# A change to a kernel

A Trainium2 kernel in raw Bass. Each change is traced through the code before it is run; then its result is given, and at the end why.

## The inputs

From the reference program:

~~~python
kernel_name = 'mk_gnn_preln_d4_gnn_r32_c58b31'
~~~

The reference program's inputs, by name, type and shape:

~~~text
x: float32 [50000, 128]
src: int32 [25000]
dst: int32 [25000]
edge_type_9: int32 [25000]
L0_gnn_W_msg: float32 [128, 128]
L0_gnn_b_msg: float32 [128]
L0_gnn_edge_embed: float32 [9, 128]
L0_gnn_W_ih: float32 [384, 128]
L0_gnn_W_hh: float32 [384, 128]
L0_gnn_b_ih: float32 [384]
L0_gnn_b_hh: float32 [384]
L1_gnn_W: float32 [128, 128]
L1_gnn_virtual_node: float32 [1, 128]
L2_gnn_coeffs_t: float32 [3]
L2_gnn_lin_weight: float32 [3, 128, 128]
L2_gnn_lin_bias: float32 [3, 128]
L2_gnn_att_src: float32 [3, 1, 4, 32]
L2_gnn_att_dst: float32 [3, 1, 4, 32]
L3_gnn_W1_l: float32 [128, 128]
L3_gnn_b1: float32 [128]
L3_gnn_W1_r: float32 [128, 128]
L3_gnn_W2_l: float32 [128, 128]
L3_gnn_b2: float32 [128]
L3_gnn_W2_r: float32 [128, 128]
~~~

## The kernel

This version passes the check below. Parts that the changes do not touch are left out, as marked.

~~~python
import concourse.bass as bass
from concourse import mybir
from concourse.alu_op_type import AluOpType as ALU
from contextlib import ExitStack
F32 = mybir.dt.float32
I32 = mybir.dt.int32
BF16 = mybir.dt.bfloat16
ACT = mybir.ActivationFunctionType
AX_X = mybir.AxisListType.X
P = 128
D = 128
NODES = 50000
EDGES = 25000
TILES = 400
NODES_PAD = P * TILES
REAL_P = NODES // TILES
GROUP = 4
GROUPS = TILES // GROUP
COLS = -(-EDGES // P)
EDGES_PAD = P * COLS
RING = 14
# ... lines 22 to 24 left out
WIDE = 144
SLOTS = WIDE - D
SPLIT = 3
STACK = 2 * SPLIT * SLOTS
HEADS = 4
HD = D // HEADS
XT_W = D + 2 * HEADS
# ... lines 32 to 41 left out
def due(value):
    return not isinstance(value, int) or value > 0
# ... lines 44 to 53 left out
    def sb(self, name, shape, dt=F32):
        return self.stack.enter_context(self.nc.sbuf_tensor(name, shape, dt))
# ... lines 56 to 62 left out
        self.stack.push(lambda kind, *_: self.clear() if kind is None else None)
        return self.stack.enter_context(self.nc.Block())
    def clear(self):
        with self.nc.Block() as block:
            @block.gpsimd
            def _(pool):
                for s in self.sems:
                    pool.sem_clear(s)
def stepper(eng, sem):
    count = [0]
    def step(ins):
        count[0] += 1
        ins.then_inc(sem, 1)
        eng.wait_ge(sem, count[0])
    return step
def earlier(K, **added):
    at = dict(K["counts"])
    for name, count in added.items():
        K["counts"][name] += count
    return at
def rows_by_group(table, width):
    return table.rearrange("(p j) d -> p (j d)", p=P)
def setup(nc, A, K):
    with ExitStack() as st:
        c = Ctx(nc, st)
        cur = c.sb("cur", [P, COLS]); prv = c.sb("prv", [P, COLS]); nxt = c.sb("nxt", [P, COLS])
        cur_i = c.sb("cur_i", [P, COLS], I32); prv_i = c.sb("prv_i", [P, COLS], I32)
        nxt_i = c.sb("nxt_i", [P, COLS], I32); typ_i = c.sb("typ_i", [P, COLS], I32)
        typ = c.sb("typ", [P, COLS]); is_end = c.sb("is_end", [P, COLS]); tmp = c.sb("tmp", [P, COLS])
        iota = c.sb("iota16", [P, 16]); tri = c.sb("tri", [P, P]); tri_t = c.sb("tri_t", [P, P])
        cur_bc = c.sb("cur_bc", [P, 2, P]); small = c.sb("small", [P, 8])
        lw = c.sb("lw", [P, 3, D]); lwt = c.sb("lwt", [P, 3, D]); w2 = c.sb("w2", [P, D])
# ... lines 95 to 101 stand in the diff
        pt = c.ps("pt", [P, 512]); pu = c.ps("pu", [P, 512]); pk = c.ps("pk", [P, 8])
        pw = c.ps("pw", [P, 512]); pe_ = c.ps("pe", [P, 512])
        head = c.sb("head_cols", [P, COLS]); one = c.sb("one_cols", [P, COLS]); count = c.sb("edge_count", [P, COLS])
        deg = c.sb("edge_deg", [P, COLS]); spare = c.sb("spare_rows", [P, COLS])
        s_ld = c.sem("setup_loaded"); s_z = c.sem("zero_ready"); s_cm = c.sem("carry_mask_ready")
        s_cc = c.sem("carry_count_ready"); s_v = c.sem("setup_vector"); s_pe = c.sem("setup_tensor"); s_bc = c.sem("setup_ready")
        s_em = c.sem("setup_emb_ready"); s_gw = c.sem("setup_gru_weights")
        block = c.phase()
        loads = [
            (cur_i, A["dst"][1:1 + EDGES_PAD].rearrange("(p c) -> p c", p=P)),
            (prv_i, A["dst"][0:EDGES_PAD].rearrange("(p c) -> p c", p=P)),
            (nxt_i, A["dst"][2:2 + EDGES_PAD].rearrange("(p c) -> p c", p=P)),
            (K["src_idx"], A["src"].rearrange("(p c) -> p c", p=P)),
            (typ_i, A["etype"].rearrange("(p c) -> p c", p=P)),
# ... lines 116 to 122 stand in the diff
            (spare, A["spare"]),
        ]
        @block.sync
        def _(sp):
            for t, src in loads:
                sp.dma_start(t[:], src).then_inc(s_ld, 16)
            sp.wait_ge(s_z, 1)
            for k in range(TILES * WIDE // CLEAR):
                sp.dma_start(rows_by_group(K["ag_wide"], WIDE)[:, k * CLEAR:(k + 1) * CLEAR],
                             K["zero"][:]).then_inc(K["wide_cleared"], 16)
        @block.vector
        def _(v):
            step = stepper(v, s_v)
            v.memset(K["zero"][:], 0.0).then_inc(s_z, 1)
            step(v.memset(K["ones"][:], 1.0))
            step(v.memset(K["eps"][:], EPS))
            step(v.memset(one[:], 1.0))
            v.wait_ge(s_ld, 16 * len(loads))
            for f, i in ((cur, cur_i), (prv, prv_i), (nxt, nxt_i), (typ, typ_i)):
                step(v.tensor_copy(f[:], i[:]))
            step(v.tensor_tensor(K["same"][:], prv[:], cur[:], ALU.is_equal))
            step(v.tensor_tensor(tmp[:], nxt[:], cur[:], ALU.is_equal))
            step(v.tensor_scalar(is_end[:], tmp[:], -1.0, 1.0, ALU.mult, ALU.add))
            step(v.tensor_scalar(tmp[:], cur[:], -SKIP, None, ALU.add))
            step(v.tensor_tensor(tmp[:], tmp[:], is_end[:], ALU.mult))
            step(v.tensor_scalar(K["dst_idx"][:], tmp[:], SKIP, None, ALU.add))
            step(v.tensor_copy(K["dst_row"][:], cur_i[:]))
            step(v.tensor_scalar(head[:], cur[:], cur[:, 0:1], K["same"][:, 0:1], ALU.is_equal, ALU.mult))
            step(v.tensor_tensor(K["head_end"][:], head[:], is_end[:], ALU.mult))
            step(v.tensor_reduce(small[:, 1:2], K["head_end"][:], AX_X, ALU.max))
            step(v.tensor_tensor(is_end[:], is_end[:], K["valid"][:], ALU.mult))
            step(v.tensor_tensor(cur[:], cur[:], spare[:], ALU.subtract))
            step(v.tensor_tensor(tmp[:], cur[:], is_end[:], ALU.mult))
            step(v.tensor_tensor(K["add_idx"][:], tmp[:], spare[:], ALU.add))
            step(v.tensor_tensor(is_end[:], is_end[:], K["head_end"][:], ALU.subtract))
            step(v.tensor_scalar(is_end[:], is_end[:], 0.0, None, ALU.max))
            step(v.tensor_tensor(tmp[:], cur[:], is_end[:], ALU.mult))
            step(v.tensor_tensor(K["add_idx_whole"][:], tmp[:], spare[:], ALU.add))
            step(v.tensor_tensor(small[:, 7:8], small[:, 1:2], K["valid"][:, 0:1], ALU.mult))
            step(v.tensor_tensor(small[:, 7:8], small[:, 7:8], cur[:, 0:1], ALU.mult))
            step(v.tensor_tensor(K["head_add_idx"][:], small[:, 7:8], spare[:, 0:1], ALU.add))
            step(v.tensor_tensor(cur[:], cur[:], spare[:], ALU.add))
            step(v.tensor_tensor_scan(count[:], K["same"][:], one[:], 0.0, ALU.mult, ALU.add))
            step(v.tensor_scalar(small[:, 2:3], cur[:, 0:1], -SKIP, None, ALU.add))
            step(v.tensor_tensor(small[:, 3:4], small[:, 1:2], small[:, 2:3], ALU.mult))
            step(v.tensor_scalar(K["head_idx"][:], small[:, 3:4], SKIP, None, ALU.add))
            step(v.tensor_scalar(typ[:], typ[:], 0.0, float(TYPES - 1), ALU.max, ALU.min))
            step(v.tensor_tensor(K["onehot"][:], typ[:].unsqueeze(2).to_broadcast([P, COLS, 16]),
                                 iota[:].unsqueeze(1).to_broadcast([P, COLS, 16]), ALU.is_equal))
            step(v.tensor_copy(cur_bc[:, 0, :], cur[:, 0:1].to_broadcast([P, P])))
            step(v.tensor_copy(cur_bc[:, 1, :], cur[:, COLS - 1:COLS].to_broadcast([P, P])))
            for o, w in ((w2[:], lw), (K["w_cat"][:, 0:D], lwt), (acol[:], cols)):
                step(v.tensor_scalar(o, w[:, 0, :], coef[:, 0:1], None, ALU.mult))
                for b in (1, 2):
                    step(v.scalar_tensor_tensor(o, w[:, b, :], coef[:, b:b + 1], o, ALU.mult, ALU.add))
            step(v.tensor_copy(ab[:, 0:D], K["ident"][:]))
            step(v.tensor_scalar(ab[:, D:D + HEADS], blk[:], acol[:, 0:1], None, ALU.mult))
            step(v.tensor_scalar(ab[:, D + HEADS:XT_W], blk[:], acol[:, 1:2], None, ALU.mult))
            step(v.tensor_copy(bias_bc[:], acol[:, 2:3].to_broadcast([P, P])))
            v.tensor_scalar(emb[:], emb[:], bm[:, 0:1], None, ALU.add).then_inc(s_em, 1)
            step(v.tensor_tensor(K["b_rz"][:], bb[:, 0, 0:2], bb[:, 1, 0:2], ALU.add))
            step(v.tensor_copy(K["b_n"][:], bb[:, :, 2]))
            v.tensor_copy(small[:, 4:5], small[:, 3:4]).then_inc(s_bc, 1)
            v.wait_ge(s_pe, 1)
            step(v.scalar_tensor_tensor(K["carry_qp"][:], pt[:, 0:P], cur[:, COLS - 1:COLS], tri[:],
                                        ALU.is_equal, ALU.mult))
            v.tensor_copy(small[:, 5:6], count[:, COLS - 1:COLS]).then_inc(s_cm, 1)
# ... lines 190 to 208 stand in the diff
            step(v.reciprocal(K["inv_edge"][:], deg[:]))
            step(v.tensor_tensor(tmp[:], K["inv_edge"][:], K["head_end"][:], ALU.mult))
            step(v.tensor_reduce(K["inv_head"][:], tmp[:], AX_X, ALU.max))
        @block.tensor
        def _(pe):
            pe.wait_ge(s_bc, 1)
            pe.transpose(pt[:, 0:P], cur_bc[:, 0, :], K["ident"][:])
            pe.transpose(pt[:, P:2 * P], cur_bc[:, 1, :], K["ident"][:])
            pe.matmul(pu[:, 0:2 * HEADS], w2[:], ab[:, D:XT_W], start=True, stop=True)
            pe.matmul(pu[:, 2 * HEADS:2 * HEADS + XT_W], bias_bc[:], ab[:],
                      start=True, stop=True).then_inc(s_pe, 1)
            pe.wait_ge(s_em, 1)
            pe.matmul(pw[:, 0:3 * D], w_msg[:], w_ih[:], start=True, stop=True)
            pe.matmul(pe_[0:STACK, 0:3 * D], emb[:], w_ih[:], start=True, stop=True).then_inc(s_gw, 1)
            pe.wait_ge(s_cm, 1)
            pe.matmul(pk[:, 0:1], K["carry_qp"][:], small[:, 5:6], start=True, stop=True).then_inc(s_cc, 1)
def edge_pass(nc, K, tag, table, sums, width, norm, node_stream=None, mean=False, into=False):
    onehot = width > D
    at = earlier(K, gathered=16 * STEPS, scattered=16 * STEPS, fix_rows=0 if into else 16, fix_written=16)
    g0, sc0 = at["gathered"], at["scattered"]
    with ExitStack() as st:
        c = Ctx(nc, st)
        n = lambda s: f"{tag}_{s}"
        gi = c.sb(n("gather_idx"), [P, RING], I32)
        si = c.sb(n("scatter_idx"), [P, RING], I32)
        g = c.sb(n("rows"), [P, RING, D])
        h = c.sb(n("norm_rows"), [P, RING, D]) if norm else g
        run = c.sb(n("run"), [P, RING, width])
        res = c.sb(n("mean"), [P, RING, width]) if mean else run
        s_res = c.sem(n("mean_done")) if mean else None
        s_hot = c.sem(n("counts_done")) if onehot else None
        bs = c.sb(n("bn"), [P, RING, 6]); mv = c.sb(n("mean_var"), [P, RING, 2])
        sd = c.sb(n("std"), [P, RING]); rs = c.sb(n("rstd"), [P, RING]); nm = c.sb(n("shift"), [P, RING])
        fix = c.sb(n("fix"), [P, width]); fixed = c.sb(n("fixed"), [P, width])
        carry = c.ps(n("carry"), [P, width])
# ... lines 244 to 252 left out
        if stream:
            PER = 7
            REST = GROUPS - STEPS * PER
# ... lines 256 to 270 left out
        if stream:
            @block.sync
            def _(sp):
                rows = rows_by_group(table, D)
                def load(i, m):
# ... lines 276 to 281 left out
                    sp.dma_start(nx[:, m, :], rows[:, bass.ds(q * (GROUP * D), GROUP * D)]).then_inc(s_nx[m], 16)
# ... lines 283 to 363 left out
        def _(v):
# ... lines 365 to 384 left out
            def body(i):
                for half in (0, 1):
# ... lines 387 to 407 left out
                    for k in range(a, a + HALF):
# ... lines 409 to 421 left out
                        if onehot:
                            if due(col):
                                v.wait_ge(s_hot, col)
                            v.scalar_tensor_tensor(run[:, k, D:width], prev[:, D:width], same,
# ... lines 426 to 442 left out
            if node_stream == "colsum":
                v.wait_ge(s_np, GROUPS)
# ... lines 445 to 456 left out
        if norm:
            @block.scalar
            def _(act):
                reg = act.alloc_register(n("act_count"))
                def node_group(i, m):
# ... lines 462 to 465 left out
                    act.copy(nr[:, m, :], K["node_rn"][:, bass.ds(q * (2 * GROUP), 2 * GROUP)]).then_inc(s_nr, 1)
                    act.wait_ge(s_nx[m], i * 16 + 16)
                    act.wait_ge(s_nr, q + 1)
                    for j in range(GROUP):
                        ins = act.activation(nh[:, m, j * D:(j + 1) * D], nx[:, m, j * D:(j + 1) * D], ACT.Relu,
                                             bias=nr[:, m, 2 * j + 1:2 * j + 2], scale=nr[:, m, 2 * j:2 * j + 1])
                        ins.then_inc(s_nh, 1)
                def body(i):
                    for half in (0, 1):
# ... lines 475 to 479 left out
                        act.activation(sd[:, a:a + HALF], mv[:, a:a + HALF, 1], ACT.Sqrt,
                                       bias=K["eps"][:, 0:1]).then_inc(s_sd, 1)
# ... lines 482 to 485 left out
                        for k in range(a, a + HALF):
# ... lines 487 to 490 left out
                            act.activation(h[:, k, :], g[:, k, :], ACT.Relu, bias=nm[:, k:k + 1],
# ... lines 492 to 522 left out
def finish_stats(nc, K, tag):
    with ExitStack() as st:
# ... lines 525 to 531 left out
        def _(act):
            act.activation(sd[:], mv[:, :, 1], ACT.Sqrt, bias=K["eps"][:, 0:1]).then_inc(s_sd, 1)
# ... lines 534 to 539 left out
def gru_nodes(nc, K, x_in, x_out):
    with ExitStack() as st:
# ... lines 542 to 545 left out
        aT = c.sb("gru_aT", [P, 2, GROUP * D]); cT = c.sb("gru_cT", [STACK, 2, GROUP * D], BF16)
        cb = c.sb("gru_counts", [P, 2, GROUP, STACK], BF16); ident_b = c.sb("gru_ident", [P, P], BF16)
# ... lines 548 to 554 left out
        pC = c.ps("gru_pC", [STACK, GROUP * D], BF16)
# ... lines 556 to 574 left out
        def _(sp):
# ... lines 576 to 595 left out
            looped(sp, body, GROUPS // GROUP)
            for q in range(GROUPS - 3, GROUPS):
                store(q, q % GROUP)
            for k in range(GROUP):
                sp.wait_ge(s_o[k], 16 * (GROUPS // GROUP))
            sp.wait_ge(s_clr, 16 * GROUPS)
        @block.gpsimd
        def _(pool):
# ... lines 604 to 621 left out
            def mix(q, b):
                pool.wait_ge(s_n, q + 1)
                pool.tensor_tensor(d[:, b, :], hT[:, b, :], nn[:, b, :], ALU.subtract).then_inc(s_d, 1)
# ... lines 625 to 635 left out
            looped(pool, body, GROUPS // GROUP)
            mix(GROUPS - 2, 0)
            mix(GROUPS - 1, 1)
        @block.scalar
        def _(act):
            def gates(q, b):
                act.wait_ge(s_gr, q + 1)
                act.activation(r[:, b, :], pR[:], ACT.Sigmoid, bias=K["b_rz"][:, 0:1]).then_inc(s_r, 1)
# ... lines 644 to 646 left out
                act.activation(nn[:, b, :], u[:, b, :], ACT.Tanh, bias=K["b_n"][:, 0:1]).then_inc(s_n, 1)
# ... lines 648 to 650 left out
                act.activation(z[:, b, :], pZ[:], ACT.Sigmoid, bias=K["b_rz"][:, 1:2]).then_inc(s_z, 1)
            def copies(q, b):
# ... lines 653 to 655 left out
                act.activation(aT[:, b, :], pB[:], ACT.Identity).then_inc(s_aT, 1)
# ... lines 657 to 666 left out
            looped(act, body, GROUPS // GROUP)
            gates(GROUPS - 1, 1)
        @block.vector
        def _(v):
# ... lines 671 to 673 left out
            def split(i, q, k):
                counts = ag[:, k, :, D:WIDE].unsqueeze(2).to_broadcast([P, GROUP, SPLIT, SLOTS])
                high, low = (cb[:, k % 2, :, a:a + STACK // 2].rearrange("p j (n t) -> p j n t", t=SLOTS)
                             for a in (0, STACK // 2))
# ... lines 678 to 682 left out
                v.tensor_tensor(low, counts, high, ALU.subtract).then_inc(s_lo, 1)
# ... lines 684 to 693 left out
            def add(i, q, k, stored):
                v.wait_ge(s_to, q + 1)
                if due(stored):
                    v.wait_ge(s_o[k], stored)
# ... lines 698 to 734 left out
            looped(v, body, GROUPS // GROUP, peel=2)
            new(GROUPS - 2, 0)
            add(0, GROUPS - 2, GROUP - 2, (GROUPS // GROUP - 1) * 16)
            n_input(GROUPS - 1, 1)
            stats(GROUPS - 2, GROUP - 2)
            new(GROUPS - 1, 1)
            add(0, GROUPS - 1, GROUP - 1, (GROUPS // GROUP - 1) * 16)
            stats(GROUPS - 1, GROUP - 1)
        @block.tensor
        def _(pe):
# ... lines 745 to 766 left out
            def gates(q, b, more=True):
# ... lines 768 to 770 left out
                for p, g, parts, done, free in ((pR, 0, "hic", s_gr, s_r), (pH, 2, "h", s_gh, s_t),
# ... lines 772 to 774 left out
                    for part in parts:
                        w, rhs = {"h": (K["w_hh"], hT), "i": (K["w_in"], aT), "c": (K["emb_in"], cT)}[part]
                        ins = pe.matmul(p[:], w[:, g * D:(g + 1) * D], rhs[:, b, :],
                                        start=(part == parts[0]), stop=(part == parts[-1]))
# ... lines 779 to 799 left out
            looped(pe, body, GROUPS // GROUP)
            gates(GROUPS - 1, 1, more=False)
            back(GROUPS - 1, 1)
def gin_nodes(nc, K, x_in, x_out):
    with ExitStack() as st:
# ... lines 805 to 811 left out
        h2 = c.sb("gin_h2", [P, 2, W]); h2T = c.sb("gin_h2T", [P, 2, W])
        xt = c.sb("gin_xt", [P, GROUP, GROUP, XT_W]); ad = c.sb("gin_ad", [P, GROUP, GROUP, HEADS])
        pA = [c.ps(f"gin_pA{b}", [P, W]) for b in range(2)]; pB = [c.ps(f"gin_pB{b}", [P, W]) for b in range(2)]
        pC = [c.ps(f"gin_pC{b}", [P, W]) for b in range(2)]; pD = [c.ps(f"gin_pD{b}", [P, 2, XT_W]) for b in range(2)]
        s_x = [c.sem(f"gin_x_in{k}") for k in range(GROUP)]; s_a = [c.sem(f"gin_sum_in{k}") for k in range(GROUP)]
        s_o = [c.sem(f"gin_x_out{k}") for k in range(GROUP)]; s_xs = [c.sem(f"gin_xt_out{k}") for k in range(GROUP)]
        s_as = [c.sem(f"gin_ad_out{k}") for k in range(GROUP)]
# ... lines 819 to 822 left out
        s_h2T = c.sem("gin_h2T_done"); s_md = c.sem("gin_xt_product"); s_xt = c.sem("gin_xt_done"); s_ad = c.sem("gin_ad_done")
        block = c.phase()
        xr, ar, xw = rows_by_group(x_in, D), rows_by_group(K["ag"], D), rows_by_group(x_out, D)
        xtw, adw = rows_by_group(K["xt"], XT_W), rows_by_group(K["ad"], HEADS)
        N = GROUPS // GROUP
        @block.sync
        def _(sp):
# ... lines 830 to 836 left out
            looped(sp, body, N)
            for k in range(GROUP):
                sp.wait_ge(s_o[k], 16 * N)
                sp.wait_ge(s_xs[k], 16 * N)
                sp.wait_ge(s_as[k], 16 * N)
        @block.gpsimd
        def _(pool):
# ... lines 844 to 861 left out
            def normalise_new(q, k):
                b = k % 2
                n1 = held(pool, reg, q + 1)
                pool.wait_ge(s_k, 1)
                pool.wait_ge(s_nm, n1)
                if due(q - 1):
                    n2 = held(pool, reg, q - 1)
                    pool.wait_ge(s_k, 1)
                    pool.wait_ge(s_tc, n2)
                for j in range(GROUP):
                    ins = pool.tensor_scalar(h2[:, b, j * D:(j + 1) * D], xo[:, k, j * D:(j + 1) * D],
                                             rs[:, b, j:j + 1], nm[:, b, j:j + 1], ALU.mult, ALU.add)
                ins.then_inc(s_h2, 1)
            def body(i):
                for k in range(GROUP):
                    q = i * GROUP + k
                    normalise(i, q, k)
                    if due(q - 1):
                        normalise_new(q - 2, (k - 2) % GROUP)
            looped(pool, body, N)
            normalise_new(GROUPS - 2, GROUP - 2)
            normalise_new(GROUPS - 1, GROUP - 1)
        @block.scalar
        def _(act):
            def turned(q, b):
                act.wait_ge(s_ta, q + 1)
                act.activation(tT[:, b, :], pA[b][:], ACT.Identity, bias=K["v_col"][:, 0:1]).then_inc(s_tT, 1)
            def deviation(q, b):
                act.wait_ge(s_mv, q + 1)
                if due(q - 1):
                    act.wait_ge(s_rs, q - 1)
                act.activation(sd[:, b, :], mv[:, b, :, 1], ACT.Sqrt, bias=K["eps"][:, 0:1]).then_inc(s_sd, 1)
# ... lines 894 to 899 stand in the diff
            def store_xt(q, k):
                act.wait_ge(s_ad, q + 1)
                act.dma_start(xtw[:, bass.ds(q * (GROUP * XT_W), GROUP * XT_W)].rearrange("p (j w) -> p j w", w=XT_W),
                             xt[:, k, :, :]).then_inc(s_xs[k], 16)
                act.dma_start(adw[:, bass.ds(q * (GROUP * HEADS), GROUP * HEADS)].rearrange("p (j w) -> p j w", w=HEADS),
                             ad[:, k, :, :]).then_inc(s_as[k], 16)
            def body(i):
                for k in range(GROUP):
                    q = i * GROUP + k
                    turned(q, k % 2)
                    if due(q):
# ... lines 911 to 927 stand in the diff
            reg = v.alloc_register("gin_vector")
            v.memset(sd[:], 1.0).then_inc(s_k, 1)
            def add_sums(i, q, k):
                v.wait_ge(s_hn, q + 1)
                v.wait_ge(s_a[k], i * 16 + 16)
                if due(q - 1):
                    v.wait_ge(s_ta, q - 1)
                v.scalar_tensor_tensor(tr[:, k % 2, :], hn[:, k % 2, :], 0.0, ag[:, k, :], ALU.max, ALU.add).then_inc(s_tr, 1)
            def add(q, k, stored):
                v.wait_ge(s_mb, q + 1)
                if due(stored):
                    v.wait_ge(s_o[k], stored)
                if due(q - 3):
                    v.wait_ge(s_h2, q - 3)
                v.scalar_tensor_tensor(xo[:, k, :], pB[k % 2][:], 0.0, x[:, k, :], ALU.max, ALU.add).then_inc(s_xo, 1)
            def stats(q, k):
                b = k % 2
                v.wait_ge(s_xo, q + 1)
                for j in range(GROUP):
                    ins = v.bn_stats(bs[:, b, j, :], xo[:, k, j * D:(j + 1) * D])
                ins.then_inc(s_bn, 1)
                if due(q - 1):
                    v.wait_ge(s_nm, q - 1)
                count = held(v, reg, q + 1)
                v.wait_ge(s_k, 1)
                v.wait_ge(s_bn, count)
                v.bn_aggr(mv[:, b, 0, :], bs[:, b, 0, :])
                for j in range(1, GROUP):
                    ins = v.bn_aggr(mv[:, b, j, :], bs[:, b, j, :])
                ins.then_inc(s_mv, 1)
            def scale(q, b):
                v.wait_ge(s_sd, q + 1)
                if due(q - 1):
                    v.wait_ge(s_h2, q - 1)
# ... lines 962 to 977 stand in the diff
                    add_sums(i, q, k)
# ... lines 979 to 986 stand in the diff
            last = GROUPS - 1
# ... lines 988 to 995 stand in the diff
            def turn(q, b):
                pe.wait_ge(s_tr, q + 1)
                if due(q - 1):
                    pe.wait_ge(s_tT, q - 1)
                for j in range(GROUP):
                    ins = pe.transpose(pA[b][:, j * D:(j + 1) * D], tr[:, b, j * D:(j + 1) * D], ident[:])
                ins.then_inc(s_ta, 1)
            def product(q, b):
                pe.wait_ge(s_tT, q + 1)
                if due(q - 1):
                    pe.wait_ge(s_xo, q - 1)
                for j in range(GROUP):
                    ins = pe.matmul(pB[b][:, j * D:(j + 1) * D], tT[:, b, j * D:(j + 1) * D], K["w1"][:],
                                    start=True, stop=True)
                ins.then_inc(s_mb, 1)
            def turn_new(q, b):
                pe.wait_ge(s_h2, q + 1)
                if due(q - 1):
                    pe.wait_ge(s_h2T, q - 1)
                for j in range(GROUP):
                    ins = pe.transpose(pC[b][:, j * D:(j + 1) * D], h2[:, b, j * D:(j + 1) * D], ident[:])
                ins.then_inc(s_tc, 1)
            def transform(q, b):
                pe.wait_ge(s_h2T, q + 1)
# ... lines 1020 to 1027 stand in the diff
                    q = i * GROUP + k
                    turn(q, k % 2)
                    if due(q - 2):
                        turn_new(q - 3, (k - 3) % 2)
                    product(q, k % 2)
                    if due(q - 2):
                        transform(q - 3, (k - 3) % 2)
            looped(pe, body, N)
            for q in range(GROUPS - 3, GROUPS):
                turn_new(q, q % 2)
                transform(q, q % 2)
def gat_gather(nc, K, G):
    at = earlier(K, gathered=16 * STEPS, scattered=16 * STEPS)
    g0, sc0 = at["gathered"], at["scattered"]
    with ExitStack() as st:
        c = Ctx(nc, st)
        gi = c.sb("gat_src", [P, RING], I32); di = c.sb("gat_dst", [P, RING], I32)
        g = c.sb("gat_rows", [P, RING, XT_W]); a = c.sb("gat_alpha", [P, RING, HEADS])
        s_start = c.sem("gat_start"); s_gi = c.sem("gat_src_ready"); s_di = c.sem("gat_dst_ready")
        s_g = K["gather_sems"]; s_a = K["scatter_sems"]
        s_cp = c.sem("gat_row_kept"); s_al = c.sem("gat_alpha_kept")
        block = c.phase()
        @block.gpsimd
        def _(pool):
            reg = pool.alloc_register("gat_pool")
            pool.memset(a[:], 0.0).then_inc(s_start, 1)
            pool.wait_ge(s_start, 1)
            def body(i):
                for k in range(RING):
                    if k % HALF == 0:
                        if due(i):
                            for kk in range(k, k + HALF):
# ... lines 1060 to 1073 left out
                    pool.indirect_dma_start(g[:, k, :], None, K["xt"], bass.IndirectOffsetOnAxis(gi[:, k:k + 1], 0),
                                            bounds_check=NODES_PAD - 1, oob_is_err=False).then_inc(s_g[k], 16)
                    pool.indirect_dma_start(a[:, k, :], None, K["ad"], bass.IndirectOffsetOnAxis(di[:, k:k + 1], 0),
# ... lines 1077 to 1079 left out
        def _(act):
            def body(i):
                for k in range(RING):
                    act.wait_ge(s_start, 1)
                    act.wait_ge(s_g[k], g0 + i * 16 + 16)
                    act.copy(G["rows"][:, bass.ds(i * RING + k, 1), :].rearrange("p a w -> p (a w)"),
# ... lines 1086 to 1096 left out
def gat_weights(nc, K, G):
    with ExitStack() as st:
# ... lines 1099 to 1104 left out
        def _(v):
# ... lines 1106 to 1111 left out
            step(v.tensor_tensor(d[:, 1:COLS, :], top[:, 0:COLS - 1, :], top[:, 1:COLS, :], ALU.subtract))
            step(v.tensor_scalar(d[:], d[:], 0.0, None, ALU.min))
            step(v.tensor_tensor(w[:], al[:], top[:], ALU.subtract))
            v.tensor_copy(pen[:, 0:1], pen[:, 1:2]).then_inc(s_d, 1)
            v.wait_ge(s_e, 2)
            step(v.tensor_tensor(rescale[:], rescale[:], K["same"][:].unsqueeze(2).to_broadcast([P, COLS, HEADS]), ALU.mult))
            for h in range(HEADS):
                step(v.tensor_tensor_scan(al[:, :, h], rescale[:, :, h], w[:, :, h], 0.0, ALU.mult, ALU.add))
            for o, src in ((G["head_den"], al), (G["head_top"], top)):
                step(v.tensor_tensor(d[:], src[:], K["head_end"][:].unsqueeze(2).to_broadcast([P, COLS, HEADS]), ALU.mult))
# ... lines 1122 to 1131 left out
def gat_sum(nc, K, G, x):
    at = earlier(K, scattered=16 * STEPS, fix_written=16)
    sc0 = at["scattered"]
    with ExitStack() as st:
# ... lines 1136 to 1154 left out
        def spread(col):
            return col.unsqueeze(2).to_broadcast([P, HEADS, HD])
# ... lines 1157 to 1193 left out
        def _(v):
# ... lines 1195 to 1197 left out
            def body(i):
                if due(i):
                    v.wait_ge(s_run, i * RING)
                rows = G["rows"][:, bass.ds(i * RING, RING), 0:D].rearrange("p c (h e) -> p c h e", h=HEADS)
                w = G["weight"][:, bass.ds(i * RING, RING), :].unsqueeze(3).to_broadcast([P, RING, HEADS, HD])
                v.tensor_tensor(wr[:].rearrange("p c (h e) -> p c h e", h=HEADS), rows, w, ALU.mult).then_inc(s_w, 1)
# ... lines 1204 to 1229 left out
            v.tensor_copy(tb[:], G["tail_top"][:].unsqueeze(2).to_broadcast([P, HEADS, P])).then_inc(s_tb, 1)
            step(v.tensor_scalar(pen[:], K["carry_pq"][:], -1.0, FAR, ALU.add, ALU.mult))
            v.wait_ge(s_pt, 1)
            step(v.tensor_tensor(cm[:], pt[:], pen[:].unsqueeze(1).to_broadcast([P, HEADS, P]), ALU.add))
            step(v.tensor_reduce(mt[:], cm[:], AX_X, ALU.max))
            step(v.tensor_tensor(mt[:], mt[:], G["head_top"][:], ALU.max))
            v.tensor_copy(mb[:], mt[:].unsqueeze(2).to_broadcast([P, HEADS, P])).then_inc(s_mb, 1)
            step(v.tensor_tensor(hs[:], G["head_top"][:], mt[:], ALU.subtract))
            v.wait_ge(s_pm, 1)
            for h in range(HEADS):
                ins = v.tensor_scalar(dd[:, h, :], pm[:, h, :], G["tail_top"][:, h:h + 1], 0.0, ALU.subtract, ALU.max)
            ins.then_inc(s_dd, 1)
            v.wait_ge(s_ex, 2)
            v.tensor_tensor(ge[:], ge[:], K["carry_qp"][:].unsqueeze(1).to_broadcast([P, HEADS, P]), ALU.mult).then_inc(s_ge, 1)
# ... lines 1244 to 1267 left out
def sage_first(nc, K, x_in, u_out, y_out):
    with ExitStack() as st:
# ... lines 1270 to 1281 left out
        s_aT = c.sem("s1_aT_done"); s_mc = c.sem("s1_product"); s_hA = c.sem("s1_h1_done"); s_md = c.sem("s1_product2")
# ... lines 1283 to 1286 left out
        N = GROUPS // GROUP
        @block.sync
        def _(sp):
# ... lines 1290 to 1304 left out
            looped(sp, body, N)
            for q in range(GROUPS - 3, GROUPS):
                store(q, q % GROUP)
            for k in range(GROUP):
                sp.wait_ge(s_uo[k], 16 * N)
                sp.wait_ge(s_yo[k], 16 * N)
        @block.gpsimd
        def _(pool):
            reg = pool.alloc_register("s1_pool")
            def body(i):
                for k in range(GROUP):
# ... lines 1316 to 1334 left out
                    pool.tensor_tensor(xb[:, k, :].rearrange("p (j d) -> p j d", d=D),
                                       x[:, k, :].rearrange("p (j d) -> p j d", d=D),
                                       K["b2_bc"][:].unsqueeze(1).to_broadcast([P, GROUP, D]), ALU.add).then_inc(s_xb, 1)
            looped(pool, body, N)
        @block.scalar
        def _(act):
            def body(i):
                for k in range(GROUP):
# ... lines 1343 to 1348 left out
                    act.activation(hA[:, k % 2, :], pC[:], ACT.Relu, bias=K["b1"][:, 0:1]).then_inc(s_hA, 1)
            def copy_u(q, k, stored):
                act.wait_ge(s_md, q + 1)
                if due(stored):
                    act.wait_ge(s_uo[k], stored)
                act.activation(uo[:, k, :], pU[k % 2][:], ACT.Identity).then_inc(s_u, 1)
            looped(act, body, N, peel=2)
            copy_u(GROUPS - 1, GROUP - 1, (N - 1) * 16)
        @block.vector
        def _(v):
            v.memset(aT[:], 0.0).then_inc(s_k, 1)
            v.wait_ge(s_k, 1)
            def add(q, k, stored):
                v.wait_ge(s_md, q + 1)
                v.wait_ge(s_xb, q + 1)
                if due(stored):
                    v.wait_ge(s_yo[k], stored)
# ... lines 1366 to 1373 left out
            looped(v, body, N, peel=2)
            add(GROUPS - 1, GROUP - 1, (N - 1) * 16)
        @block.tensor
        def _(pe):
            def second(q, k):
# ... lines 1379 to 1386 left out
                ins.then_inc(s_md, 1)
            def body(i):
                for k in range(GROUP):
                    q = i * GROUP + k
                    b = k % 2
                    pe.wait_ge(s_hn, q + 1)
                    if due(q):
                        pe.wait_ge(s_hT, q)
                    for j in range(GROUP):
                        ins = pe.transpose(pA[:, j * D:(j + 1) * D], hn[:, b, j * D:(j + 1) * D], K["ident"][:])
                    ins.then_inc(s_ta, 1)
                    pe.wait_ge(s_a[k], i * 16 + 16)
                    if due(q):
                        pe.wait_ge(s_aT, q)
                    for j in range(GROUP):
                        ins = pe.transpose(pB[:, j * D:(j + 1) * D], ag[:, k, j * D:(j + 1) * D], K["ident"][:])
                    ins.then_inc(s_tb, 1)
                    if due(q):
                        second(q - 1, k - 1)
                    pe.wait_ge(s_hT, q + 1)
                    pe.matmul(pC[:], K["w1r"][:], hT[:, b, :], start=True, stop=False)
                    pe.wait_ge(s_aT, q + 1)
                    pe.matmul(pC[:], K["w1l"][:], aT[:, b, :], start=False, stop=True).then_inc(s_mc, 1)
            looped(pe, body, N)
            second(GROUPS - 1, GROUP - 1)
def program(nc, A, out):
    with ExitStack() as st:
        c = Ctx(nc, st)
        K = {"counts": dict(gathered=0, scattered=0, fix_rows=0, fix_written=0)}
        for name, shape in (("ident", [P, P]), ("ones", [P, 1]), ("eps", [P, 1]), ("real", [P, 1]), ("valid", [P, COLS]),
                            ("same", [P, COLS]), ("carry_qp", [P, P]), ("carry_pq", [P, P]),
                            ("node_mv", [P, 2 * TILES]), ("node_rn", [P, 2 * TILES]), ("inv_edge", [P, COLS]), ("inv_head", [P, 1]),
# ... lines 1419 to 1428 stand in the diff
        K["scatter_sems"] = [c.sem(f"scattered{k}") for k in range(RING)]
        K["fix_sems"] = [c.sem("fix_rows"), c.sem("fix_written")]
        K["head_idx"] = c.sb("head_idx", [P, 1], I32); K["head_add_idx"] = c.sb("head_add_idx", [P, 1], I32)
        def dram(name, width):
            return nc.dram_tensor(name, [NODES_PAD, width], F32, kind="Internal").ap()
        K["ag_wide"], K["ag"] = dram("sums_wide", WIDE), dram("sums", D)
        K["xt"], K["ad"] = dram("gat_rows_t", XT_W), dram("gat_alpha_t", HEADS)
        x1, x2, u = (dram(n, D) for n in ("x1", "x2", "u_rows"))
        K["wide_cleared"] = c.sem("wide_cleared")
        with ExitStack() as s0:
            K["onehot"] = s0.enter_context(nc.sbuf_tensor("onehot", [P, COLS, 16], F32))
            K["zero"] = s0.enter_context(nc.sbuf_tensor("zero", [P, CLEAR], F32))
            setup(nc, A, K)
            edge_pass(nc, K, "e0", A["x"], K["ag_wide"], WIDE, True, "stats")
        finish_stats(nc, K, "f0")
        gru_nodes(nc, K, A["x"], x1)
        finish_stats(nc, K, "f1")
        edge_pass(nc, K, "e1", x1, K["ag"], D, True, "colsum")
        gin_nodes(nc, K, x1, x2)
        with ExitStack() as s2:
            G = {"rows": s2.enter_context(nc.sbuf_tensor("edge_rows", [P, COLS, XT_W], F32))}
            for name in ("alpha", "top", "rescale", "weight"):
                G[name] = s2.enter_context(nc.sbuf_tensor("edge_" + name, [P, COLS, HEADS], F32))
            for name in ("head_den", "head_top", "tail_den", "tail_top"):
                G[name] = s2.enter_context(nc.sbuf_tensor(name, [P, HEADS], F32))
            gat_gather(nc, K, G)
            gat_weights(nc, K, G)
            gat_sum(nc, K, G, x2)
        edge_pass(nc, K, "e3", x2, K["ag"], D, True, "stats", mean=True)
        finish_stats(nc, K, "f3")
        sage_first(nc, K, x2, u, out)
        edge_pass(nc, K, "e4", u, out, D, False, mean=True, into=True)
def kernel(**inputs):
    import numpy as np
    import concourse.bacc as bacc
    from concourse.bass_utils import run_bass_kernel_spmd as run
    a = {k: np.asarray(v) for k, v in inputs.items()}
    pad_e = EDGES_PAD - EDGES
    q = np.arange(P)
    e = np.arange(EDGES_PAD)
    def by_partition(v, parts):
        return np.ascontiguousarray(v.reshape(parts, D).T)
    arrays = {
        "x": np.pad(a["x"], ((0, NODES_PAD - NODES), (0, 0))),
        "src": np.pad(a["src"], (0, pad_e)),
        "dst": np.concatenate([np.array([-1], np.int32), a["dst"], np.full(pad_e, PAD_DST, np.int32),
                               np.array([-1], np.int32)]),
        "etype": np.pad(a["edge_type_9"], (0, pad_e)),
        "ident": np.eye(P, dtype=np.float32),
        "iota": np.tile(np.arange(16, dtype=np.float32), (P, 1)),
        "tri": (q[:, None] < q[None, :]).astype(np.float32),
        "tri_t": (q[:, None] > q[None, :]).astype(np.float32),
        "real": (q < NODES // TILES).astype(np.float32)[:, None],
        "valid": (e < EDGES).astype(np.float32).reshape(P, COLS),
        "spare": (NODES + (e % COLS % HALF) * P + e // COLS).astype(np.float32).reshape(P, COLS),
# ... lines 1484 to 1489 stand in the diff
        "w1": a["L1_gnn_W"], "vn": a["L1_gnn_virtual_node"].T,
        "coef": a["L2_gnn_coeffs_t"],
        "lin_w": a["L2_gnn_lin_weight"].transpose(1, 0, 2), "lin_wt": a["L2_gnn_lin_weight"].transpose(2, 0, 1),
        "att_cols": np.stack([a["L2_gnn_att_src"].reshape(3, D).T, a["L2_gnn_att_dst"].reshape(3, D).T,
                              a["L2_gnn_lin_bias"].reshape(3, D).T], 2).transpose(0, 1, 2),
        "w1l": a["L3_gnn_W1_l"].T, "w1r": a["L3_gnn_W1_r"].T,
        "w2lr": np.concatenate([a["L3_gnn_W2_l"].T, a["L3_gnn_W2_r"].T], 1),
        "b1": a["L3_gnn_b1"][:, None], "b2": a["L3_gnn_b2"],
    }
    arrays = {"in_" + k: np.ascontiguousarray(v) for k, v in arrays.items()}
    nc = bacc.Bacc("TRN2", target_bir_lowering=False, num_devices=1)
    A = {k[3:]: nc.dram_tensor(k, v.shape, mybir.dt.from_np(v.dtype), kind="ExternalInput").ap()
         for k, v in arrays.items()}
    out = nc.dram_tensor("out_rows", [NODES_PAD, D], F32, kind="ExternalOutput").ap()
    program(nc, A, out)
    r = run(nc, [arrays], core_ids=[0])
    return r.results[0]["out_rows"][:NODES]
~~~

## The check

Each version is built for the chip and then run in the instruction-level simulator with its race detector on. The run must end, and the outputs must be finite and agree with the reference within bounds. A version can fail by a data race, a semaphore race, a deadlock, NaN or inf, wrong values, a read of memory that it has not written, or a refusal by the build. The simulator fills memory that was never written with NaN and refuses most reads of bytes that still belong to an earlier tile.

## Change 1, to the kernel above

~~~diff
--- before.py
+++ after.py
@@ -95,7 +95,7 @@
         coef = c.sb("coef", [P, 3]); cols = c.sb("att_cols", [P, 3, 3]); acol = c.sb("acol", [P, 3])
         blk = c.sb("blk", [P, HEADS]); ab = c.sb("ab", [P, XT_W]); bias_bc = c.sb("bias_bc", [P, P])
         bm = c.sb("bm", [P, 1]); emb = c.sb("emb_cols", [P, STACK]); w_msg = c.sb("w_msg", [P, D])
-        w_ih = c.sb("w_ih", [P, 3 * D]); part = c.sb("part_mask", [STACK, SPLIT])
+        w_ih = c.sb("w_ih", [P, 3 * D]); part = c.sb("part_mask", [STACK, SPLIT]); pick = c.sb("pick_rows", [STACK, P])
         part_b = c.sb("emb_part", [STACK, 3 * D], BF16); part_f = c.sb("emb_part_f", [STACK, 3 * D])
         rest = c.sb("emb_rest", [STACK, 3 * D]); chosen = c.sb("emb_chosen", [STACK, 3 * D])
         bb = c.sb("bb", [P, 2, 3])
@@ -116,7 +116,7 @@
             (iota, A["iota"]), (tri, A["tri"]), (tri_t, A["tri_t"]), (K["ident"], A["ident"]),
             (lw, A["lin_w"]), (lwt, A["lin_wt"]), (coef, A["coef"].partition_broadcast(P)),
             (cols, A["att_cols"]), (blk, A["blk"]), (bm, A["b_msg"]),
-            (emb, A["emb"]), (w_msg, A["w_msg"]), (w_ih, A["w_ih"]), (part, A["part"]), (K["w_hh"], A["w_hh"]),
+            (emb, A["emb"]), (w_msg, A["w_msg"]), (w_ih, A["w_ih"]), (part, A["part"]), (pick, A["pick"]), (K["w_hh"], A["w_hh"]),
             (bb, A["b_gru"]), (K["w1"], A["w1"]), (K["vn"], A["vn"]), (K["w1l"], A["w1l"]),
             (K["w1r"], A["w1r"]), (K["w2lr"], A["w2lr"]), (K["b1"], A["b1"]),
             (K["b2_bc"], A["b2"].partition_broadcast(P)), (K["real"], A["real"]), (K["valid"], A["valid"]),
@@ -190,19 +190,23 @@
             step(v.scalar_tensor_tensor(K["carry_pq"][:], pt[:, P:2 * P], cur[:, 0:1], tri_t[:],
                                         ALU.is_equal, ALU.mult))
             step(v.tensor_copy(K["w_cat"][:, D:XT_W], pu[:, 0:2 * HEADS]))
-            step(v.tensor_copy(K["xt_bias"][:], pu[:, 2 * HEADS:2 * HEADS + XT_W]))
             v.wait_ge(s_gw, 1)
             step(v.tensor_copy(K["w_in"][:], pw[:, 0:3 * D]))
-            step(v.tensor_copy(rest[:], pe_[0:STACK, 0:3 * D]))
-            for n in range(SPLIT):
-                step(v.tensor_copy(part_b[:], rest[:]))
-                step(v.tensor_copy(part_f[:], part_b[:]))
-                if n == 0:
-                    step(v.tensor_scalar(chosen[:], part_f[:], part[:, 0:1], None, ALU.mult))
-                else:
-                    step(v.scalar_tensor_tensor(chosen[:], part_f[:], part[:, n:n + 1], chosen[:], ALU.mult, ALU.add))
-                step(v.tensor_tensor(rest[:], rest[:], part_f[:], ALU.subtract))
-            step(v.tensor_copy(K["emb_in"][:], chosen[:]))
+            def parts(out, values, width):
+                step(v.tensor_copy(rest[:, 0:width], values))
+                for n in range(SPLIT):
+                    step(v.tensor_copy(part_b[:, 0:width], rest[:, 0:width]))
+                    step(v.tensor_copy(part_f[:, 0:width], part_b[:, 0:width]))
+                    if n == 0:
+                        step(v.tensor_scalar(chosen[:, 0:width], part_f[:, 0:width], part[:, 0:1], None, ALU.mult))
+                    else:
+                        step(v.scalar_tensor_tensor(chosen[:, 0:width], part_f[:, 0:width], part[:, n:n + 1],
+                                                    chosen[:, 0:width], ALU.mult, ALU.add))
+                    step(v.tensor_tensor(rest[:, 0:width], rest[:, 0:width], part_f[:, 0:width], ALU.subtract))
+                step(v.tensor_copy(out, chosen[:, 0:width]))
+            parts(K["emb_in"][:], pe_[0:STACK, 0:3 * D], 3 * D)
+            parts(K["xt_bias"][:], pu[0:STACK, 2 * HEADS:2 * HEADS + XT_W], XT_W)
+            step(v.tensor_copy(K["one_row"][:], pick[:]))
             v.wait_ge(s_cc, 1)
             step(v.tensor_copy(small[:, 6:7], pk[:, 0:1]))
             step(v.scalar_tensor_tensor(deg[:], head[:], small[:, 6:7], count[:], ALU.mult, ALU.add))
@@ -894,6 +898,15 @@
             def turned_new(q, b):
                 act.wait_ge(s_tc, q + 1)
                 act.activation(h2T[:, b, :], pC[b][:], ACT.Relu).then_inc(s_h2T, 1)
+            def rows(q, k, stored):
+                act.wait_ge(s_md, q + 1)
+                if due(stored):
+                    act.wait_ge(s_xs[k], stored)
+                    act.wait_ge(s_as[k], stored)
+                act.activation(xt[:, k, 0:2, :], pD[0][:], ACT.Identity)
+                act.activation(xt[:, k, 2:4, :], pD[1][:], ACT.Identity).then_inc(s_xt, 1)
+                act.wait_ge(s_xt, q + 1)
+                act.copy(ad[:, k, :, :], xt[:, k, :, D + HEADS:XT_W]).then_inc(s_ad, 1)
             def store_x(q, k):
                 act.wait_ge(s_xo, q + 1)
                 act.dma_start(xw[:, bass.ds(q * W, W)], xo[:, k, :]).then_inc(s_o[k], 16)
@@ -911,17 +924,22 @@
                         deviation(q - 1, (k - 1) % 2)
                     if due(q - 2):
                         turned_new(q - 3, (k - 3) % 2)
+                    if due(q - 3):
+                        rows(q - 4, k, (i - 1) * 16)
                     if due(q - 1):
                         store_x(q - 2, (k - 2) % GROUP)
                     if due(q - 4):
                         store_xt(q - 5, (k - 5) % GROUP)
             looped(act, body, N, peel=2)
             deviation(GROUPS - 1, 1)
+            rows(GROUPS - 4, 0, (N - 1) * 16)
+            store_xt(GROUPS - 5, GROUP - 1)
             for q in range(GROUPS - 3, GROUPS):
                 turned_new(q, q % 2)
+                rows(q, q % GROUP, (N - 1) * 16)
             for q in range(GROUPS - 2, GROUPS):
                 store_x(q, q % GROUP)
-            for q in range(GROUPS - 5, GROUPS):
+            for q in range(GROUPS - 4, GROUPS):
                 store_xt(q, q % GROUP)
         @block.vector
         def _(v):
@@ -962,16 +980,6 @@
                 v.reciprocal(rs[:, b, :], sd[:, b, :]).then_inc(s_rs, 1)
                 v.wait_ge(s_rs, q + 1)
                 v.scalar_tensor_tensor(nm[:, b, :], mv[:, b, :, 0], -1.0, rs[:, b, :], ALU.mult, ALU.mult).then_inc(s_nm, 1)
-            def rows(q, k, stored):
-                v.wait_ge(s_md, q + 1)
-                if due(stored):
-                    v.wait_ge(s_xs[k], stored)
-                    v.wait_ge(s_as[k], stored)
-                bias = K["xt_bias"][:].unsqueeze(1).to_broadcast([P, 2, XT_W])
-                v.tensor_tensor(xt[:, k, 0:2, :], pD[0][:], bias, ALU.add)
-                v.tensor_tensor(xt[:, k, 2:4, :], pD[1][:], bias, ALU.add).then_inc(s_xt, 1)
-                v.wait_ge(s_xt, q + 1)
-                v.tensor_copy(ad[:, k, :, :], xt[:, k, :, D + HEADS:XT_W]).then_inc(s_ad, 1)
             def body(i):
                 for k in range(GROUP):
                     q = i * GROUP + k
@@ -979,8 +987,6 @@
                     if due(q):
                         add(q - 1, (k - 1) % GROUP, (i if k >= 1 else i - 1) * 16)
                         stats(q - 1, (k - 1) % GROUP)
-                    if due(q - 3):
-                        rows(q - 4, k, (i - 1) * 16)
                     if due(q):
                         scale(q - 1, (k - 1) % 2)
             looped(v, body, N, peel=2)
@@ -988,8 +994,6 @@
             add(last, GROUP - 1, (N - 1) * 16)
             stats(last, GROUP - 1)
             scale(last, 1)
-            for q in range(GROUPS - 4, GROUPS):
-                rows(q, q % GROUP, (N - 1) * 16)
         @block.tensor
         def _(pe):
             ident = K["ident"]
@@ -1020,8 +1024,10 @@
                 if due(q):
                     pe.wait_ge(s_xt, q)
                 for j in range(GROUP):
-                    ins = pe.matmul(pD[j // 2][:, j % 2, :], h2T[:, b, j * D:(j + 1) * D], K["w_cat"][:],
-                                    start=True, stop=True)
+                    pe.matmul(pD[j // 2][:, j % 2, :], h2T[:, b, j * D:(j + 1) * D], K["w_cat"][:],
+                              start=True, stop=False)
+                    ins = pe.matmul(pD[j // 2][:, j % 2, :], K["one_row"][:], K["xt_bias"][:],
+                                    start=False, stop=True)
                 ins.then_inc(s_md, 1)
             def body(i):
                 for k in range(GROUP):
@@ -1419,10 +1425,11 @@
                             ("head_end", [P, COLS]),
                             ("w_in", [P, 3 * D]), ("w_hh", [P, 3 * D]),
                             ("b_rz", [P, 2]), ("b_n", [P, 2]), ("w1", [P, D]), ("vn", [P, 1]), ("v_col", [P, 1]),
-                            ("w_cat", [P, XT_W]), ("xt_bias", [P, XT_W]), ("w1l", [P, D]), ("w1r", [P, D]),
+                            ("w_cat", [P, XT_W]), ("w1l", [P, D]), ("w1r", [P, D]),
                             ("w2lr", [P, 2 * D]), ("b1", [P, 1]), ("b2_bc", [P, D])):
             K[name] = c.sb(name, shape)
-        K["emb_in"] = c.sb("emb_in", [STACK, 3 * D], BF16)
+        for name, width in (("emb_in", 3 * D), ("xt_bias", XT_W), ("one_row", P)):
+            K[name] = c.sb(name, [STACK, width], BF16)
         for name in ("src_idx", "dst_idx", "add_idx", "add_idx_whole", "dst_row"):
             K[name] = c.sb(name, [P, COLS], I32)
         K["gather_sems"] = [c.sem(f"gathered{k}") for k in range(RING)]
@@ -1484,6 +1491,8 @@
         "blk": (q[:, None] // HD == np.arange(HEADS)[None, :]).astype(np.float32),
         "emb": np.tile(np.pad(a["L0_gnn_edge_embed"].T, ((0, 0), (0, SLOTS - TYPES))), (1, 2 * SPLIT)),
         "part": (np.arange(STACK)[:, None] // SLOTS % SPLIT == np.arange(SPLIT)[None, :]).astype(np.float32),
+        "pick": np.repeat((np.arange(STACK)[:, None] % SLOTS == 0) & (np.arange(STACK)[:, None] < STACK // 2),
+                          P, 1).astype(np.float32),
         "b_msg": a["L0_gnn_b_msg"][:, None],
         "w_msg": a["L0_gnn_W_msg"], "w_ih": a["L0_gnn_W_ih"].T, "w_hh": a["L0_gnn_W_hh"].T,
         "b_gru": np.stack([by_partition(a["L0_gnn_b_ih"], 3), by_partition(a["L0_gnn_b_hh"], 3)], 1),
~~~

### Trace

1. Hunks in diff order.
 - Setup gains `pick` [96, 128] fp32 in SBUF (STACK = 2*3*16 = 96).
 - `loads` gains `(pick, A["pick"])`.
 - The Vector code drops the fp32 copy of `xt_bias` and wraps the bf16 split in `parts`, called for `emb_in` and `xt_bias`, then copies `pick` into `one_row`.
 - `rows` moves from Vector to Scalar: reads `pD`, writes `xt` and `ad`, increments `s_xt` and `s_ad`.
 - The Scalar body and tail are reordered.
 - Vector loses its `rows` calls in body and tail.
 - `transform` adds a matmul of `one_row` and `xt_bias` per j.
 - `K`: `xt_bias` becomes [96, 136] bf16, `one_row` [96, 128] bf16.
 - Host: array `pick`.

2. Who writes `pick`, and is it awaited? `arrays` gets "pick", renamed `in_pick`, and `A` strips three characters, so `A["pick"]` exists. `(rows % 16 == 0) & (rows < 48)` has shape [96, 1]; `np.repeat(..., P, 1)` gives [96, 128]; the cast makes it fp32. The DMA is one of `loads`, and `v.wait_ge(s_ld, 16 * len(loads))` grows with the list, so it waits for every full increment. `step(v.tensor_copy(K["one_row"][:], pick[:]))` follows. Ones stand in rows 0, 16 and 32.

3. Does the split sum to the bias? `pe.matmul(pu[:, 8:144], bias_bc[:], ab[:])` has a stationary operand whose columns are all `acol[:, 2]`, so every output row is the same bias row, and `pu[0:STACK, 8:144]` is 96 copies of it. In `parts`, pass n rounds `rest` to bf16, adds it times `part[:, n]` into `chosen`, and subtracts it from `rest`. `part[s, n]` is 1 where s//16 % 3 == n: row 0 keeps the first part, row 16 the second, row 32 the third. Each chosen value is already a bf16 value, so the final cast loses nothing. `one_row.T @ xt_bias` thus gives first + second + third on all 128 output partitions. Rows 48 to 95 are written, finite and multiplied by zero. The numbers agree with the old bias to about 24 bits.

4. Does the second `parts` call reuse scratch safely? Every instruction goes through `step`, which increments `s_v` and waits for it, so `rest`, `part_b`, `part_f` and `chosen` are ordered. Widths: 136 is below 384. `pu` was written before `s_pe` reached 1, on which Vector waited earlier. Tensor may be running the `pk` matmul during the `pu` read, since it waits only on `s_cm`. Is that a bank conflict? `pu` is 512 fp32, a full bank, and `pk` is another tensor; the old `pu` read also came after the `s_cm` increment. The banks differ.

5. Operands of the new matmul: stationary [96, 128] bf16, moving [96, 136] bf16, output `pD[j // 2][:, j % 2, :]` [128, 136] fp32. Both start at partition 0 and agree in contraction 96. It joins an fp32 matmul in one accumulation group; the printed `gates` loop likewise puts `w_hh` fp32 and `emb_in` bf16 into one `p`, and the sums form in fp32 PSUM.

6. Do the flags spoil a neighbour? `pD[0]` is 2*136*4 = 1088 bytes, in one bank. Order: j=0 start, j=0 add, j=1 start, j=1 add. The Trainium skill's PSUM page says a first matmul clears the written bits of the whole bank but leaves the data. At j=1's start the j=0 group is already complete, so only bits are lost, not values. j=1's addition finds its own columns set and accumulates. j=2 and j=3 repeat this in `pD[1]`. The increment sits on the last addition, and the skill's TensorE page says matmuls complete in program order, so `s_md` covers all eight.

7. Scalar reads `pD` and writes `xt`: `act.wait_ge(s_md, q + 1)` precedes the reads; `transform` waits `s_xt, q` before rewriting `pD`. The first activation has no increment, but the second one's does, and ScalarE is strict FIFO by the skill. `act.wait_ge(s_xt, q + 1)` then guards the copy into `ad`, a same-engine read after write through SBUF. Scalar may read and write these memories; shapes are [128,2,136] to [128,2,136] and [128,4,4] to [128,4,4].

8. Is slot reuse counted right? At q = 4 (i=1, k=0) `rows(0, 0, 0)` has nothing due. At q = 8, `rows(4, 0, 16)` needs one store of slot 0: `store_xt(0)` was issued at q = 5. At q = 50 (i=12, k=2), `rows(46, 2, 176)` needs 11 stores of slot 2, groups 2 to 42; `store_xt(42)` was issued at q = 47. In the tail, `rows(96, 0, 384)` needs 24: groups 0 to 92, the last issued at q = 97. `rows(99, 3, 384)` needs group 95, and `store_xt(GROUPS - 5, 3)` is issued before it. No later store of that slot is in flight, so the counts cannot be met by the wrong DMA. Totals: 95 in the body, one at 95, four at the end: 100, or 25 per slot, matching `16 * N`.

9. Could Scalar, now waiting on `s_md`, deadlock? At Scalar trip q, `rows(q-4)` needs `transform(q-4)`, in Tensor trip q-1. That needs `h2T(q-4)` and `xt(q-5)`, both from Scalar trip q-1, whose `turned_new` stands before its `rows`. It also sits behind `product(q-1)`, needing `turned(q-1)`, earlier in Scalar trip q-1. `deviation(q-1)` needs Vector `stats(q-1)`, which needs `product(q-1)`, before `transform(q-4)` on Tensor. Numbers at the end: `rows(96)` needs `transform(96)`, in Tensor trip 99, which needs `xt(95)` and `turned_new(96)` from Scalar trip 99. Then `turned_new(97)`, `transform(97)` waiting `s_xt` 97, and `rows(97)` alternate in the same order on both queues. No cycle.

10. What goes with the block removed from Vector? The waits on `s_md`, `s_xs`, `s_as` and `s_xt`. Remaining Vector writes have their own: `tr` by `s_ta`, `xo` by `s_o` and `s_h2`, `mv` by `s_nm`, `rs` by `s_h2`. `turned_new` rewriting `h2T` rests on `s_tc`: `turn_new(q)` follows `transform(q-2)` on Tensor. None leaned on the lost waits.

11. Space: `K` changes by 272 + 256 - 544 = -16 bytes per partition; setup adds 512. Growth is small. `store_xt(q-5)` waits `s_ad, q-4`, from `rows(q-5)` a trip earlier on Scalar.

12. Weighing: no fault is found. The riskiest new access is Scalar writing `xt` and `ad` while earlier stores may read them, closed by `act.wait_ge(s_xs[k], stored)` and `act.wait_ge(s_as[k], stored)`; the tail holds because `store_xt(GROUPS - 5, GROUP - 1)` precedes `rows(99)`. What remains is register use on Scalar and other readers of `xt_bias` in unprinted lines. The forecast is a pass.

Verdict before the run: it passes the check (chance of passing: 88 in 100).

### Result

The version passed the check.

## Why change 1 passed

A near version deadlocked:

~~~text
DeadlockException: Deadlock detected!
simulate(): machine quiescent with 5 timeline(s) still parked — deadlock:
  Core 0: ACT waits for an instruction of its own.
  The program has branches, so an instruction said to be still to come may never run.
  Core 0: ACT is stuck at I-6283 (EventSemaphore, just before kernel.py:906): gin_xt_out3 (Sem253) is 368 and must be >= 384. ACT I-6293 (DMACopy, kernel.py:915) would add 16, but comes 6 instructions after this wait, on the same engine; 1 more instruction would add to it.
[cut]
~~~

From that version to this one:

~~~diff
--- before.py
+++ after.py
@@ -934,4 +934,5 @@
             deviation(GROUPS - 1, 1)
             rows(GROUPS - 4, 0, (N - 1) * 16)
+            store_xt(GROUPS - 5, GROUP - 1)
             for q in range(GROUPS - 3, GROUPS):
                 turned_new(q, q % 2)
@@ -939,5 +940,5 @@
             for q in range(GROUPS - 2, GROUPS):
                 store_x(q, q % GROUP)
-            for q in range(GROUPS - 5, GROUPS):
+            for q in range(GROUPS - 4, GROUPS):
                 store_xt(q, q % GROUP)
         @block.vector
~~~

The change puts waiter and issuer on one queue: `rows` waits `act.wait_ge(s_xs[k], stored)` on Scalar, and the DMAs that raise `s_xs` are issued by `store_xt`, also on Scalar. A wait there can only be met by a store issued earlier in that queue.

In the body, `store_xt(q - 5, ...)` runs for q = 5 to 99, so it covers groups 0 to 94. Slot 3 then has groups 3 to 91: 23 stores, 23 * 16 = 368. The tail's `rows(99, 3, (N - 1) * 16)` needs 24 * 16 = 384, that is group 95 as well. The line `store_xt(GROUPS - 5, GROUP - 1)` issues that store before the loop that reaches `rows(99)`.

Without it, group 95 was issued only by the closing loop from `GROUPS - 5`, after that wait. The message names this: `gin_xt_out3` is 368, must be 384, and ACT I-6293 "would add 16, but comes 6 instructions after this wait, on the same engine". The rule comes from the code and the message.

Before the change the same tail order was harmless: `rows` waited on Vector, leaving Scalar free to reach its closing `store_xt` loop. The other slots need only stores already issued: groups 92, 93 and 94 are the last required for 0, 1 and 2.

On a chip. No chip run of this version is shown, and a pass in the simulator leaves that open.

The trace in hindsight. The forecast was right. Step 8 decided it: it recounted `rows(99, 3, 384)` as needing group 95 and saw `store_xt(GROUPS - 5, 3)` issued before it, which is the 368 against 384 of the near run. Step 9 followed the wider waits between Scalar, Vector and Tensor and found no cycle. The pass settles, for the simulator, the doubts kept in step 12 about Scalar register use and other readers of `xt_bias` in left-out lines. Step 5's comparison with `gates` leans on `hT`, whose declaration is left out.

To carry over. When a block that waits for a buffer's stores moves onto the engine that issues those stores, count at each tail call how many stores that queue has already issued for the slot, and check that the awaited one precedes the wait.
